# A change to a kernel

A Trainium2 kernel in Tile. Each change is traced through the code before it is run; then its result is given, and at the end why.

## The inputs

From the reference program:

~~~python
kernel_name = 'mk_hybrid_d1_jaxref_r4_7b71c8'
~~~

The reference program's inputs, by name, type and shape:

~~~text
L0_attn_a_x: float32 [8, 512, 256]
L0_attn_a_qkv_w: float32 [768, 256]
L0_attn_a_qkv_b: float32 [768]
L0_attn_a_out_w: float32 [256, 256]
L0_attn_a_out_b: float32 [256]
L0_attn_b_Wq: float32 [256, 256]
L0_attn_b_Wk: float32 [256, 256]
L0_attn_b_Wv: float32 [256, 256]
L0_attn_b_Wo: float32 [256, 256]
L0_ffn_Wq: float32 [256, 256]
L0_ffn_routers: float32 [255, 256]
L0_ffn_leaf_keys: float32 [256, 256]
L0_ffn_leaf_values: float32 [256, 256]
L0_ffn_Wout_w: float32 [256, 256]
L0_ffn_Wout_b: float32 [256]
~~~

## The kernel

This version passes the check below.

~~~python
from collections import deque
from contextlib import ExitStack
import numpy as np
import concourse.bass as bass
import concourse.tile as tile
from concourse import mybir
from concourse._compat import with_exitstack
from concourse.masks import make_causal_mask, make_identity
F32 = mybir.dt.float32
F32R = mybir.dt.float32r
AF = mybir.ActivationFunctionType
ALU = mybir.AluOpType
AX = mybir.AxisListType
PSUM = bass.MemoryType.PSUM
P = 128
B, S, D = 8, 512, 256
H, HD = 16, 16
NG, NJ = 4, 4
NT = S // P
NC = D // P
LEAVES = 256
NODES = LEAVES - 1
DEPTH = 8
EPS = 1e-5
MASKED = -1.0e30
LOWEST = -3.0e38
SCALE = 1.0 / HD**0.5
STEPS = NG * NT * 2
LEAD = 12
FULL, TRANSPOSE, TENSOR = 12, 4, 11
START, VECTOR = 150, 3900
class Consts:
    pass
class Units:
    def __init__(self):
        self.now = 0
        self.tensor = self.vector = 0
        self.queues = [[], [], [], []]
    def add(self, gen, kind="v", delay=0, rank=2):
        entry = [kind, self.now + delay, gen]
        self.queues[rank].append(entry)
        return entry
    def _advance(self, entry):
        said = next(entry[2], None)
        if said is None:
            entry[2] = None
            for queue in self.queues:
                queue[:] = [e for e in queue if e is not entry]
        else:
            entry[0], entry[1] = said[0], self.now + said[1]
    def pull(self, *kinds):
        for kind in kinds:
            for queue in self.queues:
                for entry in queue:
                    if entry[0] == kind and entry[1] <= self.now:
                        self._advance(entry)
                        return True
        return False
    def finish(self, entry):
        while entry[2] is not None:
            self._advance(entry)
    def share(self):
        self.tensor = min(self.tensor, TENSOR // 2) + TENSOR
        self.vector = min(self.vector, VECTOR // 2) + VECTOR
    def spend(self, tensor=0, vector=0):
        self.tensor -= tensor
        self.vector -= vector
    def products(self):
        while self.tensor > 0 and self.pull("big", "small"):
            pass
    def reductions(self):
        if self.vector > 0:
            self.pull("v")
    def tick(self):
        self.now += 1
@with_exitstack
def hybrid_kernel(ctx, tc, x, a_qk, a_v, a_o, a_qk_b, a_v_b, a_o_b, b_q, b_k, b_v, b_o,
                  f_q, f_routers, f_values, f_out, f_out_b, cos, sin, leaf_scale, out):
    nc = tc.nc
    const = ctx.enter_context(tc.tile_pool(name="const", bufs=1))
    stream = ctx.enter_context(tc.tile_pool(name="stream", bufs=1))
    def load(ap, name, pool=const, tag=None):
        t = pool.tile([P, ap.shape[0] // P, ap.shape[1]], F32, tag=tag or name, name=name)
        nc.sync.dma_start(t, ap.rearrange("(c p) n -> p c n", p=P))
        return t
    def load_row(ap, name):
        t = const.tile([P, ap.shape[1]], F32, tag=name, name=name)
        nc.sync.dma_start(t, ap.to_broadcast([P, ap.shape[1]]))
        return t
    def load_as_is(ap, name):
        t = const.tile(list(ap.shape), F32, tag=name, name=name)
        nc.sync.dma_start(t, ap)
        return t
    xs = []
    def load_x(b):
        t = stream.tile([P, NT, D], F32, tag=f"x{b}", name=f"x{b}")
        nc.sync.dma_start(t, x[b].rearrange("(t p) d -> p t d", p=P))
        xs.append(t)
    ident = const.tile([P, P], F32, tag="ident", name="ident")
    make_identity(nc, ident)
    neg_half = const.tile([P, NT], F32, tag="neg_half", name="neg_half")
    nc.gpsimd.memset(neg_half, -0.5)
    ones = const.tile([P, P], F32R, tag="ones", name="ones")
    nc.vector.memset(ones.bitcast(F32), 1.0)
    ms = [const.tile([P, S], F32R, tag=f"m{i}", name=f"m{i}") for i in range(2)]
    for m in ms:
        nc.gpsimd.memset(m.bitcast(F32), 0.0)
    load_x(0)
    wa, wb = Consts(), Consts()
    qk = load(a_qk, "a_qk", tag="w_qk")
    wa.q, wa.k = qk[:, :, :D], qk[:, :, D:]
    wa.qk_b = load_as_is(a_qk_b, "a_qk_b")
    wa.v = load(a_v, "a_v", tag="w_v")
    load_x(1)
    wa.o = load(a_o, "a_o", tag="w_o")
    v_b = load_as_is(a_v_b, "a_v_b")
    out_b = load_row(a_o_b, "a_o_b")
    mask = const.tile([P, S], F32, tag="mask", name="mask")
    nc.gpsimd.memset(mask, 0.0)
    make_causal_mask(nc, mask[:, S - P :], MASKED)
    pool1 = ctx.enter_context(tc.tile_pool(name="w1", bufs=1))
    pool2 = ctx.enter_context(tc.tile_pool(name="w2", bufs=2))
    pool5 = ctx.enter_context(tc.tile_pool(name="w5", bufs=5))
    raws = [
        load(w, n, pool1, tag)
        for w, n, tag in ((f_q, "f_q", "lpT"), (f_routers, "f_routers", "th"),
                          (f_values, "f_values", "lp"), (f_out, "f_out", "out"))
    ]
    banks = ctx.enter_context(tc.tile_pool(name="banks", bufs=7, space=PSUM))
    dram = ctx.enter_context(tc.tile_pool(name="apart", bufs=2, space=bass.MemoryType.DRAM))
    ps_av = ctx.enter_context(tc.tile_pool(name="ps_av", bufs=1, space=PSUM))
    def bank(shape, name):
        return banks.tile(shape, F32, tag="ps", name=name)
    load_x(2)
    f_bias = load_row(f_out_b, "f_out_b")
    leaf_scale = load_as_is(leaf_scale, "leaf_scale")
    for b in range(3, B):
        load_x(b)
    cos = load(cos, "cos")[:, 0, :]
    sin = load(sin, "sin")[:, 0, :]
    vs, ks, qs, outs, avs, lesses = [], {}, {}, {}, {}, {}
    for i in range(2):
        v = pool1.tile([P, NT, H, HD, 2], F32, tag=f"v{i}", name=f"v{i}")
        nc.vector.memset(v, 1.0)
        vs.append(v)
    units = Units()
    wg = const.tile([P, NC, NODES], F32, tag="wg", name="wg")
    wl = const.tile([P, NC, D], F32, tag="wl", name="wl")
    def chains():
        for to, left, right in ((wg, raws[0], raws[1]), (wl, raws[2], raws[3])):
            n = to.shape[2]
            for m in range(NC):
                ps = bank([P, D], f"w{n}_{m}")
                for k in range(NC):
                    nc.tensor.matmul(
                        ps[:, :n], lhsT=left[:, k, m * P : (m + 1) * P], rhs=right[:, k, :],
                        start=k == 0, stop=k == NC - 1,
                    )
                if to is wl:
                    nc.vector.tensor_scalar(to[:, m, :], ps[:, :n], leaf_scale[:, m : m + 1], None, ALU.mult)
                else:
                    nc.scalar.copy(to[:, m, :], ps[:, :n])
                units.spend(tensor=FULL // 2)
                yield "big", 1
    def fold_bias():
        vb = pool1.tile([P, NC, P], F32, tag="vb", name="vb")
        for c in range(NC):
            nc.vector.tensor_copy(vb[:, c, :], v_b[:, c : c + 1].to_broadcast([P, P]))
        ps = bank([P, D], "vbo")
        for c in range(NC):
            nc.tensor.matmul(ps, lhsT=vb[:, c, :], rhs=wa.o[:, c, :], start=c == 0, stop=c == NC - 1)
        nc.vector.tensor_tensor(out_b, ps, out_b, ALU.add)
    def layer_norm(b, name, got):
        x = xs[b]
        stats = pool2.tile([P, NT, 6], F32, tag="ln_stats", name=f"ln_stats{name}")
        mv = pool2.tile([P, NT, 2], F32, tag="ln_mv", name=f"ln_mv{name}")
        for t in range(NT):
            nc.vector.bn_stats(stats[:, t, :], x[:, t, :])
            nc.vector.bn_aggr(mv[:, t, :], stats[:, t, :])
            units.spend(vector=D + 2 * START)
            if t == 1:
                yield "v", 0
        yield "g", 1
        less_mean = pool2.tile([P, NT], F32, tag="ln_less", name=f"ln_less{name}")
        nc.gpsimd.tensor_scalar(less_mean, mv[:, :, 0], -1.0, None, ALU.mult)
        rstd = pool2.tile([P, NT], F32, tag="ln_rstd", name=f"ln_rstd{name}")
        nc.gpsimd.tensor_scalar(rstd, mv[:, :, 1], EPS, None, ALU.add)
        nc.gpsimd.tensor_tensor(rstd, rstd, neg_half, ALU.pow)
        xn = pool2.tile([P, NT, D], F32, tag="xn", name=f"xn{name}")
        for t in range(NT):
            if t % 2 == 0:
                yield "g", 0
            nc.gpsimd.tensor_scalar(
                xn[:, t, :], x[:, t, :], less_mean[:, t : t + 1], rstd[:, t : t + 1], ALU.add, ALU.mult
            )
        got.append(xn)
    def add_bias(b, bias):
        for t in range(0, NT, 2):
            yield "g", 0
            part = xs[b][:, t : t + 2, :]
            nc.gpsimd.tensor_tensor(part, part, bias.unsqueeze(1).to_broadcast([P, 2, D]), ALU.add)
    def transposed(dst, src, c, name):
        ps = bank([P, NT, P], name)
        for t in range(NT):
            nc.tensor.transpose(ps[:, t, :], src[:, t, c * P : (c + 1) * P], ident)
        nc.scalar.copy(dst[:, c, :], ps.rearrange("p t q -> p (t q)"))
        units.spend(tensor=TRANSPOSE)
    def by_tokens(srcT, w, n, name, evict, delay=0):
        t = 0
        while t < NT:
            yield "big", delay
            delay = 0
            count = 2 if t < NT - 1 and units.tensor > FULL // 2 else 1
            ps = bank([P, 2, D], f"{name}_{t}")
            for i in range(count):
                for c in range(NC):
                    nc.tensor.matmul(
                        ps[:, i, :n], lhsT=srcT[:, c, (t + i) * P : (t + i + 1) * P], rhs=w[:, c, :],
                        start=c == 0, stop=c == NC - 1,
                    )
            units.spend(tensor=FULL * count // 2)
            evict(ps, t, count)
            t += count
    def halves(raw, hl, which, n, c):
        on = nc.vector if n >= B else nc.gpsimd
        on.tensor_tensor(hl[:, 1, :], raw, hl[:, 0, :].bitcast(F32), ALU.subtract)
        if n >= B:
            units.spend(vector=S + START)
        if n >= B:
            at, step, groups = 2 * c, 4, slice(0, NG)
        else:
            at, step, groups = 0, 2, slice(2 * c, 2 * c + 2)
        for half in range(2):
            src = hl.bitcast(F32)[:, half, :]
            if which:
                nc.sync.dma_start(ks[n].bitcast(F32)[at + half :: step, groups, :], src)
            else:
                nc.sync.dma_start(qs[n][0].bitcast(F32)[at + half :: step, groups, :], src)
                nc.sync.dma_start(qs[n][1].bitcast(F32)[at + 1 - half :: step, groups, :], src)
    def pre(n):
        causal, b = divmod(n, B)
        if n == B:
            wqk = const.tile([P, NC, 2 * D], F32, tag="w_qk", name="b_qk")
            for i, a in enumerate((b_q, b_k)):
                nc.sync.dma_start(wqk[:, :, D * i : D * (i + 1)], a.rearrange("(c p) n -> p c n", p=P))
            wb.q, wb.k = wqk[:, :, :D], wqk[:, :, D:]
            wb.v = load(b_v, "b_v", tag="w_v")
        w = wb if causal else wa
        got = []
        yield from layer_norm(b, f"n{n}", got)
        xn = got[0]
        xnT = pool2.tile([P, NC, S], F32, tag="xnT", name=f"xnT{n}")
        qs[n] = [pool2.tile([P, NG, S], F32R, tag=f"q{i}", name=f"q{i}_{n}") for i in range(2)]
        ks[n] = pool2.tile([P, NG, S], F32R, tag="k", name=f"k{n}")
        for c in range(NC):
            yield "small", 0 if c else 1
            transposed(xnT, xn, c, f"xt{n}_{c}")
        def values(ps, t, count):
            for i in range(count):
                to = vs[n % 2][:, t + i, :, :, 0]
                nc.scalar.copy(to, ps[:, i, :].rearrange("p (h d) -> p h d", h=H))
        free = (n - 1) * STEPS + 2 + LEAD
        vals[n] = units.add(by_tokens(xnT, w.v, D, f"v{n}", values), "big", max(1, free - units.now), rank=3)
        for which in range(2):
            wt = (w.q, w.k)[which]
            raws, hls = [], []
            for c in range(NC):
                yield "big", 0 if c or which else 1
                ps = bank([P, S], f"qk{n}{which}{c}")
                for k in range(NC):
                    nc.tensor.matmul(
                        ps, lhsT=wt[:, k, c * P : (c + 1) * P], rhs=xnT[:, k, :],
                        start=k == 0, stop=k == NC - 1,
                    )
                units.spend(tensor=FULL)
                hls.append(pool2.tile([P, 2, S], F32R, tag="hl", name=f"hl{n}{which}{c}"))
                if causal:
                    units.spend(vector=2 * (S + START))
                    for i, table in enumerate((cos, sin) if c == 0 else (sin, cos)):
                        raws.append(pool1.tile([P, S], F32, tag=f"r{c}{i}", name=f"r{n}{which}{c}{i}"))
                        nc.vector.tensor_tensor(raws[-1], ps, table, ALU.mult)
                else:
                    raws.append(pool1.tile([P, S], F32, tag=f"r{which}{c}", name=f"r{n}{which}{c}"))
                    at = 2 * which + c
                    for to in (raws[c], hls[c][:, 0, :]):
                        nc.scalar.activation(to, ps, AF.Identity, bias=w.qk_b[:, at : at + 1])
            for c in range(NC):
                yield "g", 0 if c else 1
                if causal:
                    nc.gpsimd.tensor_tensor(raws[c], raws[c], raws[2 + c], (ALU.subtract, ALU.add)[c])
                else:
                    halves(raws[c], hls[c], which, n, c)
            if causal:
                yield "g", 1
                for c in range(NC):
                    nc.scalar.copy(hls[c][:, 0, :], raws[c])
                for c in range(NC):
                    yield "v", 0 if c else 1
                    halves(raws[c], hls[c], which, n, c)
        if n == 0:
            fold_bias()
        if not causal:
            yield from add_bias(b, out_b)
    def passes(todo):
        for i in range(len(todo[0][1])):
            for ps, operands in todo:
                lhsT, rhs = operands[i]
                nc.tensor.matmul(ps, lhsT=lhsT, rhs=rhs, start=i == 0, stop=i == len(operands) - 1)
    def maxima(n, g, u):
        causal = n >= B
        qt = (u + LEAD // 2) % NT
        if u == 0:
            lesses[n, g] = pool2.tile([P, NJ, NT], F32, tag="most", name=f"most{n}_{g}")
        most = lesses[n, g]
        width = (qt + 1) * P if causal else S
        got, todo = [], []
        for j in range(NJ):
            ps = bank([P, S], f"mx{n}_{g}_{qt}_{j}")
            rows = slice(32 * j, 32 * j + 32)
            rhs = ks[n][rows, g, :width]
            todo.append((ps[:, :width], [(q[rows, g, qt * P : (qt + 1) * P], rhs) for q in qs[n]]))
            got.append((j, ps))
        passes(todo)
        units.spend(vector=NJ * (width + START + (START // 2 if causal else 0)))
        for j, ps in got:
            at = most[:, j, qt : qt + 1]
            if causal:
                seen = pool1.tile([P, S], F32, tag="seen", name=f"seen{n}_{g}_{qt}_{j}")
                nc.vector.tensor_tensor_reduce(
                    out=seen[:, :width], in0=ps[:, :width], in1=mask[:, S - width :], scale=1.0,
                    scalar=LOWEST, op0=ALU.add, op1=ALU.max, accum_out=at,
                )
            else:
                nc.vector.tensor_reduce(at, ps, AX.X, ALU.max)
        if u == NT - 1:
            most = lesses.pop((n, g))
            less = pool2.tile([P, NJ, 2, NT], F32R, tag="less", name=f"less{n}_{g}")
            nc.vector.tensor_scalar(less[:, :, 0, :], most, -1.0, None, ALU.mult)
            nc.vector.scalar_tensor_tensor(
                less[:, :, 1, :], most, -1.0, less[:, :, 0, :].bitcast(F32), ALU.mult, ALU.subtract
            )
            units.spend(vector=2 * (2 * NJ + START))
            units.add(put(n, g, less), "row", 2, rank=0)
    def put(n, g, less):
        ps = bank([2 * NJ * NT, P], f"lessT{n}_{g}")
        nc.tensor.transpose(ps, less.bitcast(F32).rearrange("p j h t -> p (j h t)"), ident)
        rows = pool2.tile([2 * NJ * NT, P], F32, tag="rows", name=f"rows{n}_{g}")
        nc.scalar.copy(rows, ps)
        nc.sync.dma_start(ms[g % 2].bitcast(F32)[:: HD, :], rows)
        return
        yield
    def scores(n, g, kt):
        first = kt * P if n >= B else 0
        got, todo = [], []
        for j in range(NJ):
            ps = bank([P, S], f"st{n}_{g}_{kt}_{j}")
            rows = slice(32 * j, 32 * j + 32)
            lhsT = ks[n][rows, g, kt * P : (kt + 1) * P]
            todo.append((ps[:, : S - first], [(lhsT, q[rows, g, first:]) for q in qs[n]]
                         + [(ones[rows, :], ms[g % 2][rows, first:])]))
            got.append(ps)
        passes(todo)
        pts = []
        for pair in range(2):
            pt = pool5.tile([P, 2, S], F32, tag="pt", name=f"pt{n}_{g}_{kt}_{pair}")
            for i, ps in enumerate(got[2 * pair : 2 * pair + 2]):
                nc.scalar.activation(pt[:, i, : S - first], ps[:, : S - first], AF.Exp, scale=SCALE)
            if n >= B:
                nc.gpsimd.affine_select(
                    out=pt[:, :, :P], in_=pt[:, :, :P], pattern=[[0, 2], [1, P]],
                    compare_op=ALU.is_ge, fill=0.0, base=0, channel_multiplier=-1,
                )
            pts.append(pt)
        return pts
    def weigh(n, g, kt, pts):
        if kt == 0:
            avs[n, g] = ps_av.tile([P, S], F32, tag="av", name=f"av{n}_{g}")
        av = avs[n, g]
        first = kt * P if n >= B else 0
        for j in range(NJ):
            nc.tensor.matmul(
                av[32 * j : 32 * j + 32, first:], lhsT=vs[n % 2][:, kt, g * NJ + j, :, :].rearrange("p d s -> p (d s)"),
                rhs=pts[j // 2][:, j % 2, : S - first], start=kt == 0, stop=kt == NT - 1,
            )
        if kt == NT - 1:
            o4 = pool1.tile([P, S], F32, tag="o4", name=f"o4{n}_{g}")
            nc.scalar.copy(o4, avs.pop((n, g)))
            if g == 0:
                outs[n] = (
                    pool2.tile([P, NC, S], F32, tag="out", name=f"out{n}"),
                    pool2.tile([P, NC, S // HD], F32, tag="few", name=f"few{n}"),
                )
            outT, few = outs[n]
            to, c = slice(g % 2 * 64, g % 2 * 64 + 64), g // 2
            nc.sync.dma_start(few[to, c, :], o4[1 :: 2 * HD, :])
            nc.sync.dma_start(outT[to, c, :], o4[::2, :])
            if g % 2:
                units.add(divide(n, c), "v", 3, rank=0)
    trees, vals = {}, {}
    def divide(n, c):
        outT, few = outs[n]
        inv = pool2.tile([P, S // HD], F32, tag="inv", name=f"inv{n}_{c}")
        nc.vector.reciprocal(inv, few[:, c, :])
        units.spend(vector=8 * S // HD + START)
        apart = dram.tile([H // NC, S], F32, tag="apart", name=f"apart{n}_{c}")
        nc.sync.dma_start(apart.rearrange("h (a r) -> (h a) r", a=HD), inv)
        den = pool1.tile([P, S], F32, tag="den", name=f"den{n}_{c}")
        nc.sync.dma_start(den, apart.unsqueeze(1).to_broadcast([H // NC, HD, S]))
        yield "g", 6
        nc.gpsimd.tensor_tensor(outT[:, c, :], outT[:, c, :], den, ALU.mult)
        if c == NC - 1:
            trees[n] = units.add(post(n), "big", 2)
    def to_x(b):
        def add(ps, t, count):
            part = xs[b][:, t : t + count, :]
            nc.vector.tensor_tensor(part, ps[:, :count, :], part, ALU.add)
            units.spend(vector=count * D + START)
        return add
    def post(n):
        causal, b = divmod(n, B)
        if n == B:
            wb.o = load(b_o, "b_o", tag="w_o")
        outT = outs.pop(n)[0]
        yield from by_tokens(outT, (wb if causal else wa).o, D, f"y{n}", to_x(b))
        yield "v", 1
        yield from tree(n, b)
    def tree(n, b):
        got = []
        yield from layer_norm(b, f"t{n}", got)
        xn = got[0]
        xnT = pool2.tile([P, NC, S], F32, tag="xnT", name=f"txnT{n}")
        for c in range(NC):
            yield "small", 0 if c else 1
            transposed(xnT, xn, c, f"txt{n}_{c}")
        th = pool1.tile([P, NT, LEAVES], F32, tag="th", name=f"th{n}")
        def gates(ps, t, count):
            nc.scalar.activation(
                th[:, t : t + count, :NODES], ps[:, :count, :NODES], AF.Tanh, scale=0.5
            )
        if n:
            units.finish(trees[n - 1])
        yield from by_tokens(xnT, wg, NODES, f"z{n}", gates, 1)
        yield from add_bias(b, f_bias)
        lp = None
        for level in range(DEPTH):
            m = 1 << level
            new = pool1.tile([P, NT, 2 * m], F32, tag=f"lp{level % 2}" if level < DEPTH - 1 else "lp",
                             name=f"lp{n}_{level}")
            pairs = new.rearrange("p t (n s) -> p t n s", s=2)
            of_level = th[:, :, m - 1 : 2 * m - 1]
            for side, one in enumerate((-1.0, 1.0)):
                if level == DEPTH - 1 or (side == 0 and level in (0, 3, 5, 6)):
                    yield "v", 0
                if lp is None:
                    nc.vector.tensor_scalar(pairs[:, :, :, side], of_level, one, None, ALU.add)
                else:
                    nc.vector.scalar_tensor_tensor(
                        pairs[:, :, :, side], of_level, one, lp, ALU.add, ALU.mult
                    )
                units.spend(vector=NT * m + START)
            lp = new
        lpT = pool1.tile([P, NC, S], F32, tag="lpT", name=f"lpT{n}")
        for c in range(NC):
            yield "small", 0 if c else 1
            transposed(lpT, lp, c, f"lt{n}_{c}")
        yield from by_tokens(lpT, wl, D, f"ty{n}", to_x(b), 1)
        if n >= B:
            nc.sync.dma_start(out[b].rearrange("(t p) d -> p t d", p=P), xs[b])
    def place(i):
        n, i = divmod(i, STEPS)
        g, i = divmod(i, 2 * NT)
        return n, g, i // 2
    total = 2 * B * STEPS
    pres = {0: units.add(pre(0), rank=1)}
    units.finish(pres.pop(0))
    units.finish(vals.pop(0))
    pres[1] = units.add(pre(1), rank=1)
    units.add(chains(), "big", 2)
    waiting = deque()
    for i in range(-LEAD, total + 2):
        ahead = i + LEAD
        if ahead < total and ahead % STEPS == 0:
            n = ahead // STEPS
            if n in pres:
                units.finish(pres.pop(n))
            if 0 < n < 2 * B - 1:
                if n + 1 >= B:
                    units.finish(trees[n + 1 - B])
                pres[n + 1] = units.add(pre(n + 1), rank=1)
        if i % STEPS == 0 and i // STEPS in vals:
            units.finish(vals.pop(i // STEPS))
        if i % 2 == 0:
            units.share()
            if ahead < total:
                maxima(*place(ahead))
            units.products()
        else:
            if 0 <= i < total:
                waiting.append((*place(i), scores(*place(i))))
            if len(waiting) > 1 or (i >= total and waiting):
                weigh(*waiting.popleft())
            units.pull("row")
        units.reductions()
        units.pull("g")
        units.tick()
    while any(units.queues):
        for kind in ("row", "big", "small", "v", "g"):
            units.pull(kind)
        units.tick()
    in_program_order(tc)
def in_program_order(tc):
    last = {}
    order = mybir.DependencyInfo(mybir.DependencyClass.NoSync, mybir.DependencyReason.DATA)
    for ins in list(tc.nc.cur_bb.bb.instructions):
        if ins.engine in last:
            tc.add_manual_dep(ins, last[ins.engine].name, order, reason="in_program_order")
        last[ins.engine] = ins
def _layouts(inputs):
    get = lambda name: np.asarray(inputs["L0_" + name])
    by_head = np.arange(D).reshape(NG, NJ, HD)
    a_order = np.concatenate([by_head[2 * c : 2 * c + 2].transpose(1, 2, 0).reshape(-1) for c in (0, 1)])
    b_order = np.concatenate([by_head[:, :, s::2].transpose(1, 2, 0).reshape(-1) for s in (0, 1)])
    qkv_w, qkv_b = get("attn_a_qkv_w"), get("attn_a_qkv_b")
    arrays = {
        "x": get("attn_a_x"),
        "a_qk": np.concatenate([qkv_w[:D][a_order], qkv_w[D : 2 * D][a_order]]).T,
        "a_v": qkv_w[2 * D :].T,
        "a_o": get("attn_a_out_w").T,
        "a_qk_b": np.concatenate([qkv_b[:D][a_order], qkv_b[D : 2 * D][a_order]]).reshape(4, P).T,
        "a_v_b": qkv_b[2 * D :].reshape(NC, P).T,
        "a_o_b": get("attn_a_out_b").reshape(1, D),
        "b_q": get("attn_b_Wq")[b_order].T,
        "b_k": get("attn_b_Wk")[b_order].T,
        "b_v": get("attn_b_Wv").T,
        "b_o": get("attn_b_Wo").T,
        "f_q": get("ffn_Wq"),
        "f_routers": get("ffn_routers").T,
        "f_values": get("ffn_leaf_values").T,
        "f_out": get("ffn_Wout_w").T,
        "f_out_b": get("ffn_Wout_b").reshape(1, D),
    }
    rates = (10000.0 ** (-(2.0 * np.arange(HD // 2)) / HD)).astype(np.float32)
    angles = (np.arange(S, dtype=np.float32)[None, :] * rates[:, None]).astype(np.float64)
    rows = np.tile(np.repeat(np.arange(HD // 2), NG), NJ)
    arrays["cos"] = np.cos(angles).astype(np.float32)[rows]
    arrays["sin"] = np.sin(angles).astype(np.float32)[rows]
    lefts = DEPTH - np.array([bin(i).count("1") for i in range(LEAVES)])
    arrays["leaf_scale"] = ((-1.0) ** lefts * 0.5**DEPTH).astype(np.float32).reshape(NC, P).T
    return {name: np.ascontiguousarray(a) for name, a in arrays.items()}
def kernel(**inputs):
    import concourse.bacc as bacc
    from concourse.bass_utils import run_bass_kernel_spmd
    nc = bacc.Bacc("TRN2", target_bir_lowering=False, num_devices=1)
    arrays = _layouts(inputs)
    args = {
        name: nc.dram_tensor(name, a.shape, mybir.dt.from_np(a.dtype), kind="ExternalInput").ap()
        for name, a in arrays.items()
    }
    args["out"] = nc.dram_tensor("out", (B, S, D), F32, kind="ExternalOutput").ap()
    with tile.TileContext(nc) as tc:
        hybrid_kernel(tc, **args)
    r = run_bass_kernel_spmd(nc, [arrays], core_ids=[0])
    return r.results[0]["out"]
~~~

## The check

Each version is built for the chip and then run in the instruction-level simulator with its race detector on. The run must end, and the outputs must be finite and agree with the reference within bounds. A version can fail by a data race, a semaphore race, a deadlock, NaN or inf, wrong values, a read of memory that it has not written, or a refusal by the build. The simulator fills memory that was never written with NaN and refuses most reads of bytes that still belong to an earlier tile. Tile gives a tile its slot at its first write; tiles of one tag take their slots in the order in which the code first writes them, while other ready work may be reordered; a deadlock over slots is found when the kernel is built.

## Change 1, to the kernel above

~~~diff
--- before.py
+++ after.py
@@ -27,6 +27,7 @@
 SCALE = 1.0 / HD**0.5
 STEPS = NG * NT * 2
 LEAD = 12
+EARLY = 6
 FULL, TRANSPOSE, TENSOR = 12, 4, 11
 START, VECTOR = 150, 3900
 class Consts:
@@ -35,7 +36,7 @@
     def __init__(self):
         self.now = 0
         self.tensor = self.vector = 0
-        self.queues = [[], [], [], []]
+        self.queues = [[], [], [], [], []]
     def add(self, gen, kind="v", delay=0, rank=2):
         entry = [kind, self.now + delay, gen]
         self.queues[rank].append(entry)
@@ -260,7 +261,7 @@
                 to = vs[n % 2][:, t + i, :, :, 0]
                 nc.scalar.copy(to, ps[:, i, :].rearrange("p (h d) -> p h d", h=H))
         free = (n - 1) * STEPS + 2 + LEAD
-        vals[n] = units.add(by_tokens(xnT, w.v, D, f"v{n}", values), "big", max(1, free - units.now), rank=3)
+        vals[n] = units.add(by_tokens(xnT, w.v, D, f"v{n}", values), "big", max(1, free - units.now), rank=4)
         for which in range(2):
             wt = (w.q, w.k)[which]
             raws, hls = [], []
@@ -483,10 +484,12 @@
             n = ahead // STEPS
             if n in pres:
                 units.finish(pres.pop(n))
+        if ahead < total and (ahead + EARLY) % STEPS == 0:
+            n = (ahead + EARLY) // STEPS
             if 0 < n < 2 * B - 1:
                 if n + 1 >= B:
                     units.finish(trees[n + 1 - B])
-                pres[n + 1] = units.add(pre(n + 1), rank=1)
+                pres[n + 1] = units.add(pre(n + 1), rank=1 if n + 1 >= B else 3)
         if i % STEPS == 0 and i // STEPS in vals:
             units.finish(vals.pop(i // STEPS))
         if i % 2 == 0:
~~~

### Trace

1. The diff, in order.
 - `EARLY = 6`: a Python constant.
 - `self.queues` gains a fifth list.
 - `vals[n]` moves from rank 3 to rank 4.
 - `pre(n+1)` is now added when `(ahead + EARLY) % STEPS == 0`, six trips earlier, with rank 3 for `n + 1 < B`. It touches tags `q0`, `q1`, `k`, `hl` (2 slots each), `xn`, `xnT` and the `ps` banks. `finish(pres.pop(n))` stays at `ahead % STEPS == 0`.

2. Fifth queue: ranks run 0 to 4, and `pull`, `_advance` and `any(units.queues)` iterate over all lists. No index falls outside.

3. Bookkeeping of `pres`: STEPS = 4*4*2 = 32. Entry 1 is added before the loop. Entry 2 comes at `ahead` = 26, entry 15 at 442, and each is popped at 32(n+1). `trees[n + 1 - B]` for n = 7 is `trees[0]`, wanted at `ahead` = 218 and created long before. No key is missing.

4. Does `pre(2)` overlap `pre(1)`? Hand run of `pre(1)`:
 - LN at 0 and 1, g at 2 to 4, transposes at 6.
 - q products at 8, halves at 9 and 10.
 - k products at 12 and 14, halves at 15 and 16, bias at 17 and 18.

 `vals[1]`, ready at 14, finishes at 20. Nothing of `pre(1)` remains at 26.

5. Hand run of `pre(2)` from 26. No tree or divide is pending; `divide(0,0)` is added after `weigh(0,1,3)` at `ahead` = 29 and is ready at 32. Rank 3 therefore delays nothing here.
 - 26, 27: statistics; the vector budget is positive.
 - 28, 29, 30: GpSimd normalisation, then `yield "small"` for 31.
 - 32: tensor budget 16, both transposes, 8 left.
 - 34: budget 5 + 11 = 16; q c=0 leaves 4, q c=1 leaves -8.
 - 35, 36: `halves` for q, whose DMAs write `qs[2]`.
 - 38: budget 3 + 11 = 14; k c=0, then k c=1 at budget 2.

6. Which tile does `qs[2]` replace? Tags `q0` and `q1` have two slots, so `qs[2]` takes the slots of `qs[0]`. The last readers of `qs[0]` are `scores(0, 3, kt)`, at odd i = 25, 27, 29, 31, meaning `ahead` = 37, 39, 41, 43. The DMAs issued at 35 must wait for TensorE matmuls traced up to 43.

7. Is that wait harmful by itself? The row DMA of `put(0, 3)` is queued after the u=3 maxima at 30 and is pulled at 33, before the blocked DMA on the sync queue. The remaining scores of problem 0 need nothing from later sync DMAs, so this wait alone is no cycle.

8. Does another engine block behind that DMA? Tag `hl` has two slots, and q c=0 and c=1 fill both. At 38 the k product runs `for to, ... in (raws[c], hls[c][:, 0, :]): nc.scalar.activation(...)`. Its third `hl` tile needs the first one's slot, held until the DMA of step 6 has read it. So a ScalarE activation traced at 38 waits for the scores matmuls of 43.

9. Do those matmuls need ScalarE? `scores` evacuates its four banks through `nc.scalar.activation(..., AF.Exp)`. `in_program_order` chains every engine's instructions in traced order, and the Trainium skill's PSUM page calls the ScalarE queue strict FIFO. The exps of kt=1, 2, 3 (39, 41, 43) therefore sit behind the blocked activation.
 Banks: seven. The blocked activation holds the k c=0 bank, and kt=1 takes four. The second k bank is also unevacuated, so one is left. The four of kt=2 need kt=1's exps, so kt=2 and kt=3 cannot complete.

10. The cycle: the `hl` activation waits for the `qs[2]` DMA; that DMA waits for the release of `qs[0]`; the release waits for `scores(0,3,3)`; those matmuls wait for banks; the banks wait for exps behind the activation. Engine order is fixed, so no schedule escapes.

11. Does the same arithmetic leave the kernel above free? With `pre(2)` added at 32, everything moves by six: halves at 41 and 42, k at 44, after the last scores at 43. All exps then precede the third `hl` write. The spare was one trip; the change removes six.

12. Remaining places: `ms`, `less`, `rows` and the `av` bank keep their traced positions. The rank of causal `pre` stays 1. No unwritten read appears.

13. Forecast: the slot cycle at problem 2 is certain and is found when the schedule is built, before any value is computed.

Verdict before the run: it deadlocks (chance of passing: 4 in 100).

### Result

The version deadlocked.

~~~text
DeadlockException: Deadlock detected!
Tile q0_2_996 (needed by I-1114, InstDMACopy from kernel.py::239) is waiting for a slot of tag 'q0' of pool 'w2' (bufs=2); all of that tag's slots are held by q0_0_168, q0_1_341.
Tile hl210_1190 (needed by I-1193, InstActivation from kernel.py::287) is waiting for a slot of tag 'hl' of pool 'w2' (bufs=2); all of that tag's slots are held by hl200_1072, hl201_1079.
Tile mx1_1_3_0_1235 (needed by I-1239, InstMatmult from kernel.py::309) is waiting for a slot of tag 'ps' of pool 'banks' (bufs=7); all of that tag's slots are held by lessT1_0_1227, qk210_1187, qk211_1194, st0_3_2_0_1201, st0_3_2_1_1202, st0_3_2_2_1203, st0_3_2_3_1204.
If the tiles on a line above must be live at the same time, raise bufs= for their tag or give some of them another tag.
  line 563, in kernel: with tile.TileContext(nc) as tc:
~~~

## Trying a fix

Steps 8 to 10 found this: `hl210` waits on `hl200` and `hl201`, held by the DMA into `q0_2`, which waits for `q0_0`. `mx1_1_3_0` is the starved bank request. A repair must trace the k products after trip 43; enlarging tags would overfill nearly exhausted SBUF.

~~~diff
--- before.py
+++ after.py
@@ -267,5 +267,6 @@
             raws, hls = [], []
             for c in range(NC):
-                yield "big", 0 if c or which else 1
+                held = (n - 1) * STEPS + LEAD - units.now if which else 0
+                yield "big", max(0 if c or which else 1, held)
                 ps = bank([P, S], f"qk{n}{which}{c}")
                 for k in range(NC):
~~~

Problem 2's k products wait for trip 44, after the last scores of problem 0 at 43, so the third `hl` write follows their exps. Every later problem gets the same margin. Statistics, transposes and q products stay early. The q DMA still waits in the sync queue, but the next row it delays is first needed at 45. The risk is `pre(8)` replacing `w_qk` and `w_v` at 218; a hand count ends problem 7's readers near 212. Chance of passing: 84 in 100.

The patched version passed the check.

The run confirms that the slot cycle is gone; the patched version was not run on a chip. The patch cures the fault and gives up the early start of the k products. It also holds those of causal problems, a hold that no run tested alone. "A repair must trace the k products after trip 43" claims too much: the third `hl` write is what closes the cycle. The space claim was not tested.

## Why change 1 failed

The deciding rule comes from the code and the message: two slots per tag, seven banks and a fixed order per engine leave no way out. Before the change, `pre(2)` was added at 32, so its k products came at 44, one trip after the last reader of `qs[0]`. The repair's `held` restores that bound for the k products and leaves the earlier stages free; no check is silenced.

On a chip. The build stops while the instructions are being ordered, so no program exists and nothing reaches a chip.

The trace in hindsight. The forecast of the trace was right; steps 6, 8 and 10 decided it. Step 5 is false in "38: budget 3 + 11 = 14; k c=0": `st0_3_2_0_1201` follows `qk211_1194`, and those scores fall at 41, so the k products fell in trip 40. Step 4 is false in its trips and in "Nothing of `pre(1)` remains at 26": `units.finish(pres.pop(0))` and `units.finish(vals.pop(0))` spend 80 of the tensor budget before the loop, so `products` pulls nothing before 14, the k products of `pre(1)` fall at 24 and 26, and its GpSimd steps at 27 to 30. Step 5's trips from "28, 29, 30" on are therefore false as well: `pre(1)` is pulled first, as it would be at rank 1 too, so `pre(2)` normalises at 31 to 33, transposes at 34 and has its q products at 36. Its `halves` fall at 37 and 39, because the GpSimd step of `divide(0,0)`, ready at 38 with rank 0, takes trip 38. Step 6's "issued at 35" should read 37. Step 8's "traced at 38" repeats this. Step 9 is false in "exps of kt=1, 2, 3": the message lists no `st0_3_1` bank, so only kt=2 and 3 were behind, and "kt=1 takes four" is false too. "The four of kt=2 need kt=1's exps" is false: kt=2 held its four banks, `lessT1_0` took the seventh, and `mx1_1_3_0` blocked first. Step 11 is false only in "everything moves by six" and "the change removes six": with `pre(2)` added at 32, `halves` do fall at 41 and 42 and k at 44, four, three and four trips after the true 37, 39 and 40, and the spare is one trip. For problem 2 the patched version holds the k products and what follows them until 44, leaves the earlier stages early, and passes, which agrees with the third `hl` write as the link that closed the cycle.

To carry over. When a producer is moved earlier under a fixed order per engine, find the last reader of each tile whose slot it takes, and check whether that reader, or anything it waits for through engine order, slots or banks, waits for the new write.
